# Cross-attention with layer norm, then a top-2 mixture of eight gated experts

A Trainium2 kernel in raw Bass, and a series of changes to it. Each change is traced through the code, then its result is given.

The tensor engine runs the attention of four batches through the PSUM bank fills listed in `FILLS`, and the scalar and vector engines empty them, counted by `act_drained` and `dve_drained`. The expert work follows the list `GROUPS`: batches 2 and 3 go through every expert as dense groups, while the rows of batches 0 and 1 are scattered by expert into `xs_rows` and come back through `xin` as sorted groups of up to two tiles. The experts' weights and activations are split into a high and a low float32r part, the weights by the scalar and Pool engines, and multiplied in three terms. Most of the experts' working buffers have two slots chosen by `k % 2` or `s % 2`. Every engine has its own instruction stream, and counted semaphores order them.

## The inputs

The reference program's inputs, by name, type and shape:

~~~text
x: float32 [4, 256, 256]
ctx_1024: float32 [4, 256, 128]
L0_xattn_Wq: float32 [128, 128]
L0_xattn_bq: float32 [128]
L0_xattn_Wk: float32 [128, 128]
L0_xattn_bk: float32 [128]
L0_ffn_router_gate: float32 [8, 256]
L0_ffn_expert_gate_up: float32 [8, 256, 256]
L0_ffn_expert_down: float32 [8, 128, 256]
~~~

## The kernel

This version passes the check below. Parts that the changes do not touch are left out, as marked.

~~~python
import concourse.bass as bass
from concourse import mybir
from contextlib import ExitStack
def cross_attention_moe_kernel(
    nc: bass.Bass,
    x: bass.AP,
    ctx_feats: bass.AP,
    Wq: bass.AP,
    bq: bass.AP,
    Wk: bass.AP,
    bk: bass.AP,
    router_gate: bass.AP,
    gate_up: bass.AP,
    down: bass.AP,
    out: bass.AP,
):
    f32 = mybir.dt.float32
    f32r = mybir.dt.float32r
    i32 = mybir.dt.int32
    u32 = mybir.dt.uint32
    ALU = mybir.AluOpType
    ACT = mybir.ActivationFunctionType
    AX = mybir.AxisListType
    P = 128
    B, L, N = x.shape
    D = Wq.shape[0]
    E = router_gate.shape[0]
    I = down.shape[1]
    EPS = 1e-5
    NT = N // P
    LT = L // P
    T = B * LT
    SB = 2
    ST = SB * LT
    SLOT_TILES = (2 * ST * P + E * (P - 1)) // P
    SG = (SLOT_TILES + 1) // 2
    GU_LOADS = 4
    EL = E // GU_LOADS
    WARM_UP = 8
    ctx = ExitStack()
    with ctx:
        def sb(name, shape, dt=f32):
            return ctx.enter_context(nc.sbuf_tensor(name, shape, dt))
        def sem(name):
            return ctx.enter_context(nc.semaphore(name))
        xs_rows = nc.dram_tensor("xs_rows", [SLOT_TILES * P, N], f32).ap()
        ys_rows = nc.dram_tensor("ys_rows", [SLOT_TILES * P, N], f32).ap()
        x_sb = sb("x_sb", [P, T, N])
        x1_sb = sb("x1_sb", [P, T, N])
        ctx_sb = sb("ctx_sb", [P, T, D])
        wqk_sb = sb("wqk_sb", [P, 2, D])
        bias_sb = sb("bias_sb", [P, 2])
        gate_sb = sb("gate_sb", [E, N])
        gu_raw = sb("gu_raw", [P, E, NT, 2 * I])
        down_raw = sb("down_raw", [P, E, N])
        W = sb("W", [P, E, 6, N], f32r)
        warm = sb("warm", [P, P])
        ident = sb("ident", [P, P])
        before = sb("before", [P, P])
        ones = sb("ones", [P, P])
        zeros = sb("zeros", [P, N])
        minus_half = sb("minus_half", [P, LT])
        expert_no = sb("expert_no", [P, ST, E], i32)
        expert_id = sb("expert_id", [P, ST, E])
        thr_no = sb("thr_no", [P, E, E, ST], i32)
        thr = sb("thr", [P, E, E, ST])
        tile_no = sb("tile_no", [1, SLOT_TILES, E - 1], i32)
        tile_id = sb("tile_id", [1, SLOT_TILES, E - 1])
        wqkT = sb("wqkT", [P, 2, P])
        gateT = sb("gateT", [P, NT, 2, E], f32r)
        ctxT = sb("ctxT", [P, B, N])
        qT = sb("qT", [P, B, N])
# ... lines 73 to 78 left out
        ln = sb("ln", [P, 2, LT, N])
        lnT = sb("lnT", [P, 2, NT, L])
        neg_max = sb("neg_max", [P, T])
        probs = sb("probs", [P, 2, LT, N])
        denom = sb("denom", [P, T])
        rdenom = sb("rdenom", [P, T])
        probsT = sb("probsT", [P, 2, NT, N])
        stats2 = sb("stats2", [P, T, 6])
        mean_var2 = sb("mean_var2", [P, T, 2])
        var_eps2 = sb("var_eps2", [P, T])
        rstd2 = sb("rstd2", [P, T])
        hs = sb("hs", [P, T, N])
        hsT_hi = sb("hsT_hi", [P, B, NT, L], f32r)
        hsT_lo = sb("hsT_lo", [P, B, NT, L], f32r)
        logits = sb("logits", [P, T, E])
        top = sb("top", [P, T, 8])
# ... lines 95 to 98 left out
        one_e = sb("one_e", [P, T])
        w_top = sb("w_top", [P, T, 2])
        is_top = sb("is_top", [P, 2, T, E])
        w_is_top = sb("w_is_top", [P, 2, T - ST, E])
        scores = sb("scores", [P, T - ST, E])
        chosen = sb("chosen", [P, ST + 1, E])
        over = sb("over", [P, E, E, ST])
        first_tile = sb("first_tile", [P, E])
        place = sb("place", [P, ST, E])
        own_place = sb("own_place", [P, 2, ST, E])
        slot_f = sb("slot_f", [P, 2, ST])
        tile_expert_f = sb("tile_expert_f", [1, SLOT_TILES])
        slot = sb("slot", [P, 2, ST], u32)
        began = sb("began", [1, SLOT_TILES, E - 1])
        tile_expert = sb("tile_expert", [1, SLOT_TILES], i32)
        xin = sb("xin", [P, SLOT_TILES, N])
        xsT_hi = sb("xsT_hi", [P, 2, NT, 2, P], f32r)
        xsT_lo = sb("xsT_lo", [P, 2, NT, 2, P], f32r)
        tanh_g = sb("tanh_g", [P, 2, 2, I])
        gated = sb("gated", [P, 2, 2, I])
        h = sb("h", [P, 2, 2, I])
        hT_hi = sb("hT_hi", [P, 2, 2, P], f32r)
        hT_lo = sb("hT_lo", [P, 2, 2, P], f32r)
        ys = sb("ys", [P, 2, 2, N])
        yg = sb("yg", [P, 2, ST, N])
        part = sb("part", [P, ST, N])
        BANKS = [ctx.enter_context(nc.psum_tensor(f"bank{i}", [P, 512], f32)) for i in range(8)]
        ACC, GU, HT, XT, YS = (0, 1), (2, 3), 4, 5, 6
        x_in = [sem(f"x_in{b}") for b in range(B)]
        ctx_in = [sem(f"ctx_in{b}") for b in range(B)]
        w_in = [sem("wq_in"), sem("wk_in")]
        bias_in = sem("bias_in")
        gate_in = sem("gate_in")
        gu_in = [sem(f"gu_in{i}") for i in range(GU_LOADS)]
        down_in = [sem(f"down_in{i}") for i in range(2)]
# ... lines 134 to 158 left out
        gu_hi_ready = sem("gu_hi_ready")
        gu_lo_ready = sem("gu_lo_ready")
        down_hi_ready = sem("down_hi_ready")
        down_lo_ready = sem("down_lo_ready")
        rows_scattered = sem("rows_scattered")
        xin_in = [sem(f"xin_in{s}") for s in range(SG)]
# ... lines 165 to 169 left out
        gated_ready = sem("gated_ready")
        h_ready = sem("h_ready")
        ht_filled = sem("ht_filled")
        ht_hi_ready = sem("ht_hi_ready")
        ht_lo_ready = sem("ht_lo_ready")
        down_filled = sem("down_filled")
        ys_ready = sem("ys_ready")
        ys_stored = [sem(f"ys_stored{i}") for i in range(2)]
        yg_in = [sem(f"yg_in{j}") for j in range(ST)]
        part_ready = sem("part_ready")
        out_ready = sem("out_ready")
        stored = sem("stored")
        FILLS = ["wq", "wk", "C0", "Q0", "K0", "C1", "E0", "Q1", "K1", "C2", "E1", "X0", "Q2", "K2", "C3", "A0", "E2",
                 "gate", "M0", "X1", "A1", "Q3", "K3", "M1", "E3", "X2", "A2", "H0", "M2", "L0", "H1", "X3", "A3", "L1",
                 "M3", "H2", "R", "L2", "H3", "L3"]
        BESIDE = FILLS.index("A3")
        BANK = {name: i % 8 if i < BESIDE else (5, 6, 7)[i % 3] for i, name in enumerate(FILLS)}
        ACT_READS = ["C0", "Q0", "C1", "Q1", "E0", "C2", "E1", "X0", "Q2", "C3", "A0", "E2", "X1", "A1", "Q3", "E3", "X2",
                     "A2", "X3", "A3"]
        DVE_READS = ["wq", "wk", "K0", "K1", "K2", "gate", "M0", "K3", "M1", "H0", "M2", "L0", "H1", "L1", "M3", "H2", "R",
                     "L2", "H3", "L3"]
        GROUPS = ([("dense", e, 2) for e in range(4)] + [("dense", e, 3) for e in range(4)]
                  + [("sorted", s, None) for s in range(SG)]
                  + [("dense", e, 2) for e in range(4, E)] + [("dense", e, 3) for e in range(4, E)])
        NG = len(GROUPS)
        FIRST_SORTED = GROUPS.index(("sorted", 0, None))
        def filled(name):
            return FILLS.index(name) + 1
        def wait_drained(eng, name):
            if name in DVE_READS:
                eng.wait_ge(dve_drained, DVE_READS.index(name) + 1)
            else:
                eng.wait_ge(act_drained, ACT_READS.index(name) + 1)
        def batch(name):
            return int(name[-1])
        def tiles(b):
            return slice(b * LT, (b + 1) * LT)
        def sorted_tiles(s):
            return min(2, SLOT_TILES - 2 * s)
        def group_tiles(k):
            return sorted_tiles(GROUPS[k][1]) if GROUPS[k][0] == "sorted" else 2
        block = ctx.enter_context(nc.Block())
        @block.sync
        def _(sp):
            def load_x(b):
                sp.dma_start(x_sb[:, tiles(b)], x[b].rearrange("(t q) n -> q t n", q=P)).then_inc(x_in[b], 16)
            def load_ctx(b):
                sp.dma_start(ctx_sb[:, tiles(b)], ctx_feats[b].rearrange("(t q) n -> q t n", q=P)).then_inc(ctx_in[b], 16)
            def load_gu(i):
                es = slice(i * EL, (i + 1) * EL)
                sp.dma_start(gu_raw[:, es], gate_up[es].rearrange("e (k q) f -> q e k f", q=P)).then_inc(gu_in[i], 16)
            def load_down(i):
                es = slice(i * E // 2, (i + 1) * E // 2)
                sp.dma_start(down_raw[:, es], down[es].rearrange("e i n -> i e n")).then_inc(down_in[i], 16)
            load_ctx(0)
            sp.dma_start(wqk_sb[:, 1], Wk).then_inc(w_in[1], 16)
            load_x(0)
            load_ctx(1)
            load_x(1)
            load_ctx(2)
            load_gu(0)
            load_x(2)
            load_ctx(3)
            load_x(3)
            load_gu(1)
            load_down(0)
            load_gu(2)
            load_gu(3)
            load_down(1)
            sp.wait_ge(zeros_ready, 1)
            sp.dma_start(xs_rows.rearrange("(t q) n -> q t n", q=P),
                         zeros[:].rearrange("q (o n) -> q o n", o=1).broadcast_to([P, SLOT_TILES, N])).then_inc(rows_zeroed, 16)
            sp.wait_ge(rows_scattered, 16 * 2 * ST)
            for s in range(SG):
                n = sorted_tiles(s)
                rows = xs_rows[2 * s * P:(2 * s + n) * P]
                sp.dma_start(xin[:, 2 * s:2 * s + n], rows.rearrange("(t q) n -> q t n", q=P)).then_inc(xin_in[s], 16)
            for s in range(SG):
                n = sorted_tiles(s)
                sp.wait_ge(ys_ready, s + 1)
                rows = ys_rows[2 * s * P:(2 * s + n) * P]
                sp.dma_start(rows.rearrange("(t q) n -> q t n", q=P), ys[:, s % 2, 0:n]).then_inc(ys_stored[s % 2], 16)
            for i, b in enumerate(list(range(SB)) + list(range(SB, B))):
                sp.wait_ge(out_ready, i + 1)
                sp.dma_start(out[b].rearrange("(t q) n -> q t n", q=P), x1_sb[:, tiles(b)]).then_inc(stored, 16)
            sp.wait_ge(stored, 16 * B)
        @block.gpsimd
        def _(pool):
# ... lines 258 to 268 left out
            nc.gpsimd.iota(thr_no[:], pattern=[[0, E], [0, E], [P, ST]], base=0,
                           channel_multiplier=0).then_inc(consts, 1)
            nc.gpsimd.iota(tile_no[:], pattern=[[1, SLOT_TILES], [0, E - 1]], base=0,
                           channel_multiplier=0).then_inc(consts, 1)
            def inv_sqrt(b):
                pool.wait_ge(var_ready, b + 1)
                nc.gpsimd.tensor_tensor(rstd[:, tiles(b)], var_eps[:, tiles(b)], minus_half[:], ALU.pow).then_inc(rstd_ready, 1)
            def inv_sqrt2(b):
                pool.wait_ge(var2_ready, b + 1)
                nc.gpsimd.tensor_tensor(rstd2[:, tiles(b)], var_eps2[:, tiles(b)], minus_half[:],
                                        ALU.pow).then_inc(rstd2_ready, 1)
            def gu_lo_part(e):
                pool.wait_ge(gu_hi_ready, e + 1)
                hi = W[:, e, 0:2].rearrange("q k (two i) -> q k two i", two=2)
                lo = W[:, e, 2:4].rearrange("q k (two i) -> q k two i", two=2)
                nc.gpsimd.tensor_tensor(lo, gu_raw[:, e].rearrange("q k (i two) -> q k two i", two=2), hi.bitcast(f32),
                                        ALU.subtract).then_inc(gu_lo_ready, 1)
            def down_split(e):
                if e % (E // 2) == 0:
                    pool.wait_ge(down_in[e // (E // 2)], 16)
                nc.gpsimd.tensor_copy(W[:, e, 4], down_raw[:, e]).then_inc(down_hi_ready, 1)
                pool.wait_ge(down_hi_ready, e + 1)
                nc.gpsimd.tensor_tensor(W[:, e, 5], down_raw[:, e], W[:, e, 4].bitcast(f32),
                                        ALU.subtract).then_inc(down_lo_ready, 1)
            for b in range(B):
                inv_sqrt(b)
# ... lines 295 to 325 left out
        def _(pe):
            def wait_bank_free(i, name):
                upto = FILLS.index(name) if name else len(FILLS)
                earlier = [u for u in FILLS[:upto] if BANK[u] == i]
                if earlier:
                    wait_drained(pe, earlier[-1])
            def att(name):
# ... lines 333 to 336 left out
                if name in ("wq", "wk"):
                    i = "qk".index(name[1])
                    pe.wait_ge(w_in[i], 16)
                    last = nc.tensor.transpose(dst[:, 0:P], wqk_sb[:, i], ident[:])
                elif name[0] == "C":
                    pe.wait_ge(ctx_in[b], 16)
                    for t in range(LT):
                        last = nc.tensor.transpose(dst[:, t * P:(t + 1) * P], ctx_sb[:, b * LT + t], ident[:])
                elif name[0] in "QK":
                    i = "QK".index(name[0])
                    wait_drained(pe, "wq" if i == 0 else "wk")
                    wait_drained(pe, f"C{b}")
                    last = nc.tensor.matmul(dst[:, 0:N], wqkT[:, i], ctxT[:, b], start=True, stop=True)
                elif name[0] == "E":
                    wait_drained(pe, f"Q{b}")
                    wait_drained(pe, f"K{b}")
                    for t in range(NT):
                        last = nc.tensor.matmul(halves[:, t], qT[:, b, t * P:(t + 1) * P], kT[:, b], start=True, stop=True)
                elif name[0] in "XAH":
                    if name[0] == "X":
# ... lines 357 to 364 left out
                    for t in range(LT):
                        for c in range(NT):
                            last = nc.tensor.transpose(halves[:, c, t * P:(t + 1) * P], src[:, t, c * P:(c + 1) * P], ident[:])
                elif name == "gate":
                    pe.wait_ge(gate_in, 16)
                    for c in range(NT):
                        last = nc.tensor.transpose(dst[:, c * E:(c + 1) * E], gate_sb[:, c * P:(c + 1) * P], ident[0:E, 0:E])
                elif name[0] == "M":
                    wait_drained(pe, f"X{b}")
                    wait_drained(pe, f"A{b}")
                    for t in range(LT):
                        for c in range(NT):
                            last = nc.tensor.matmul(halves[:, t], lnT[:, b % 2, c, t * P:(t + 1) * P], probsT[:, b % 2, c],
                                                    start=(c == 0), stop=(c == NT - 1))
                elif name[0] == "L":
                    wait_drained(pe, "gate")
                    pe.wait_ge(hi_ready, b + 1)
                    wait_drained(pe, f"H{b}")
                    for t in range(LT):
                        terms = [(a, c) for a in (hsT_hi, hsT_lo) for c in range(NT)]
                        for i, (a, c) in enumerate(terms):
                            last = nc.tensor.matmul(dst[:, t * 2 * E:(t + 1) * 2 * E], a[:, b, c, t * P:(t + 1) * P],
                                                    gateT[:, c].rearrange("q s e -> q (s e)"),
                                                    start=(i == 0), stop=(i == len(terms) - 1))
                elif name == "R":
                    pe.wait_ge(chosen_ready, 1)
                    last = nc.tensor.matmul(dst[:, 0:(ST + 1) * E], before[:], chosen[:].rearrange("q t e -> q (t e)"),
                                            start=True, stop=False, skip_group_check=True)
                    for i in range(1, ST + 1):
                        last = nc.tensor.matmul(dst[:, i * E:(ST + 1) * E], ones[:],
                                                chosen[:, 0:ST + 1 - i].rearrange("q t e -> q (t e)"),
                                                start=False, stop=(i == ST), skip_group_check=True)
                last.then_inc(att_filled, 1)
            experts = []
            def load_experts():
                pe.wait_ge(tile_expert_ready, 1)
                for i in range(SLOT_TILES):
                    experts.append(pe.value_load(tile_expert[0:1, i:i + 1], min_val=0, max_val=E - 1))
            def expert(k, t):
                kind, n, _ = GROUPS[k]
                return n if kind == "dense" else experts[2 * n + t]
            def transpose_rows(s):
# ... lines 407 to 414 left out
                for t in range(sorted_tiles(s)):
                    for c in range(NT):
                        last = nc.tensor.transpose(dst[:, c, t], xin[:, 2 * s + t, c * P:(c + 1) * P], ident[:])
                last.then_inc(xt_filled, 1)
            def gate_up_group(k):
                kind, n, b = GROUPS[k]
                if k < 2:
                    wait_bank_free(GU[k], None)
                else:
                    pe.wait_ge(h_ready, k - 1)
                if kind == "dense":
                    wait_drained(pe, f"H{b}")
                    pe.wait_ge(hi_ready, b + 1)
                    pe.wait_ge(gu_lo_ready, n + 1)
                else:
                    pe.wait_ge(gu_lo_ready, E)
                    pe.wait_ge(xt_hi_ready, n + 1)
                    pe.wait_ge(xt_lo_ready, n + 1)
                dst = BANKS[GU[k % 2]]
                for t in range(group_tiles(k)):
                    e = expert(k, t)
                    terms = [(lo, half, c) for lo, half in ((0, 1), (0, 0), (1, 0)) for c in range(NT)]
                    for i, (lo, half, c) in enumerate(terms):
# ... lines 438 to 441 left out
                        last = nc.tensor.matmul(dst[:, t * N:(t + 1) * N], a, W[:, e, 2 * half + c],
                                                start=(i == 0), stop=(i == len(terms) - 1))
                last.then_inc(gu_filled, 1)
            def transpose_h(k):
                if k == 0:
                    wait_bank_free(HT, None)
                else:
                    pe.wait_ge(ht_hi_ready, k)
                    pe.wait_ge(ht_lo_ready, k)
                pe.wait_ge(h_ready, k + 1)
                for t in range(group_tiles(k)):
                    last = nc.tensor.transpose(BANKS[HT][:, t * P:(t + 1) * P], h[:, k % 2, t], ident[:])
                last.then_inc(ht_filled, 1)
            def down_group(k):
                kind, n, b = GROUPS[k]
                pe.wait_ge(ht_hi_ready, k + 1)
                pe.wait_ge(ht_lo_ready, k + 1)
                if kind == "dense":
                    pe.wait_ge(down_lo_ready, n + 1)
                    if n == 0:
                        wait_bank_free(ACC[b - SB], None)
                    dst = BANKS[ACC[b - SB]]
                else:
                    pe.wait_ge(down_lo_ready, E)
                    if n == 0:
                        wait_bank_free(YS, None)
# ... lines 468 to 470 left out
                for t in range(group_tiles(k)):
                    e = expert(k, t)
                    for i, (a, part_) in enumerate(((hT_lo, 4), (hT_hi, 5), (hT_hi, 4))):
# ... lines 474 to 477 left out
                        last = nc.tensor.matmul(dst[:, t * N:(t + 1) * N], a[:, k % 2, t], W[:, e, part_],
                                                start=first, stop=end, skip_group_check=True)
                last.then_inc(down_filled, 1)
            pe.wait_ge(warm_ready, 1)
            for _ in range(WARM_UP):
# ... lines 483 to 503 left out
        def _(act):
# ... lines 505 to 509 left out
            def split_gu(e):
                if e % EL == 0:
                    act.wait_ge(gu_in[e // EL], 16)
                hi = W[:, e, 0:2].rearrange("q k (two i) -> q k two i", two=2)
                nc.scalar.copy(hi, gu_raw[:, e].rearrange("q k (i two) -> q k two i", two=2)).then_inc(gu_hi_ready, 1)
            def layernorm(b):
                act.wait_ge(neg_mr_ready, b + 1)
                if b >= 2:
                    act.wait_ge(att_filled, filled(f"X{b - 2}"))
                for t in range(LT):
                    j = b * LT + t
                    nc.scalar.activation(ln[:, b % 2, t], x_sb[:, j], ACT.Identity, bias=neg_mr[:, j:j + 1],
                                         scale=rstd[:, j:j + 1]).then_inc(ln_ready, 1)
# ... lines 523 to 546 left out
            def hs_hi(b):
                act.wait_ge(att_filled, filled(f"H{b}"))
                v = BANKS[BANK[f"H{b}"]][:].rearrange("q (k r) -> q k r", k=NT)
                nc.scalar.copy(hsT_hi[:, b], v).then_inc(hi_ready, 1)
            def gap_exp(i, ts):
                act.wait_ge(gap_ready, i + 1)
                nc.scalar.activation(e_gap[:, ts], gap[:, ts], ACT.Exp).then_inc(egap_ready, 1)
            def tanh(k):
                n = group_tiles(k)
                act.wait_ge(gu_filled, k + 1)
                if k >= 2:
                    act.wait_ge(gated_ready, k - 1)
                g = BANKS[GU[k % 2]][:].rearrange("q (t two i) -> q t two i", t=2, two=2)[:, 0:n, 0]
                nc.scalar.activation(tanh_g[:, k % 2, 0:n], g, ACT.Tanh, scale=0.5).then_inc(tanh_ready, 1)
            def ht_hi(k):
                n = group_tiles(k)
                act.wait_ge(ht_filled, k + 1)
                if k >= 2:
                    act.wait_ge(down_filled, k - 1)
                nc.scalar.copy(hT_hi[:, k % 2, 0:n].rearrange("q t r -> q (t r)"),
                               BANKS[HT][:, 0:n * P]).then_inc(ht_hi_ready, 1)
            def xt_hi(s):
                n = sorted_tiles(s)
                act.wait_ge(xt_filled, s + 1)
                if s >= 2:
                    act.wait_ge(gu_filled, FIRST_SORTED + s - 1)
                v = BANKS[XT][:].rearrange("q (k t r) -> q k t r", k=NT, t=2)[:, :, 0:n]
                nc.scalar.copy(xsT_hi[:, s % 2, :, 0:n], v).then_inc(xt_hi_ready, 1)
            def evict_ys(s):
                n = sorted_tiles(s)
                act.wait_ge(down_filled, FIRST_SORTED + s + 1)
                if s >= 2:
                    act.wait_ge(ys_stored[s % 2], 16 * (s // 2))
                nc.scalar.copy(ys[:, s % 2, 0:n].rearrange("q t n -> q (t n)"), BANKS[YS][:, 0:n * N]).then_inc(ys_ready, 1)
# ... lines 581 to 628 left out
        def _(dve):
            steps = [0]
            def step(ins):
                ins.then_inc(dve_step, 1)
                steps[0] += 1
                dve.wait_ge(dve_step, steps[0])
            def step_on(ins):
                ins.then_inc(dve_step, 1)
                steps[0] += 1
            def joined():
                dve.wait_ge(dve_step, steps[0])
            def mean_and_var(src, b, st, mv, ve, ready):
                for j in range(b * LT, (b + 1) * LT):
                    step_on(nc.vector.bn_stats(st[:, j], src[:, j]))
                joined()
                for j in range(b * LT, (b + 1) * LT):
                    step_on(nc.vector.bn_aggr(mv[:, j], st[:, j]))
                joined()
                nc.vector.tensor_scalar_add(ve[:, tiles(b)], mv[:, tiles(b), 1], EPS).then_inc(ready, 1)
            def stats1(b):
                dve.wait_ge(x_in[b], 16)
                mean_and_var(x_sb, b, stats, mean_var, var_eps, var_ready)
            def neg_mean_rstd(b):
                dve.wait_ge(rstd_ready, b + 1)
                nc.vector.scalar_tensor_tensor(out=neg_mr[:, tiles(b)], in0=mean_var[:, tiles(b), 0], scalar=-1.0,
                                               in1=rstd[:, tiles(b)], op0=ALU.mult, op1=ALU.mult).then_inc(neg_mr_ready, 1)
            def att(name):
# ... lines 656 to 664 left out
                elif name == "gate":
                    dve.wait_ge(att_filled, filled(name))
                    v = src[:, 0:NT * E].rearrange("q (c e) -> q c e", c=NT)
                    step(nc.vector.tensor_copy(gateT[:, :, 0], v))
                    nc.vector.tensor_tensor(gateT[:, :, 1], v, gateT[:, :, 0].bitcast(f32), ALU.subtract).then_inc(dve_drained, 1)
# ... lines 670 to 679 left out
                elif name[0] == "H":
                    dve.wait_ge(hi_ready, b + 1)
                    v = src[:].rearrange("q (k r) -> q k r", k=NT)
                    nc.vector.tensor_tensor(hsT_lo[:, b], v, hsT_hi[:, b].bitcast(f32), ALU.subtract).then_inc(dve_drained, 1)
                elif name[0] == "L":
                    dve.wait_ge(att_filled, filled(name))
                    v = src[:, 0:LT * 2 * E].rearrange("q (t s e) -> q t e s", t=LT, s=2)
                    nc.vector.tensor_reduce(logits[:, tiles(b)], v, AX.X, ALU.add).then_inc(dve_drained, 1)
                    dve.wait_ge(dve_drained, DVE_READS.index(name) + 1)
            def normalise_probs(b):
                dve.wait_ge(exp_ready, LT * (b + 1))
                step(nc.vector.reciprocal(rdenom[:, tiles(b)], denom[:, tiles(b)]))
                for t in range(LT):
                    j = b * LT + t
                    last = nc.vector.tensor_scalar(probs[:, b % 2, t], probs[:, b % 2, t], rdenom[:, j:j + 1], None, ALU.mult)
                last.then_inc(probs_ready, 1)
            def normalise_x1(b):
                dve.wait_ge(rstd2_ready, b + 1)
                for j in range(b * LT, (b + 1) * LT):
                    nc.vector.tensor_scalar(hs[:, j], x1_sb[:, j], mean_var2[:, j, 0:1], rstd2[:, j:j + 1],
                                            ALU.subtract, ALU.mult).then_inc(hs_ready, 1)
            def choose(ts, n):
                for j in range(ts.start, ts.stop):
                    step_on(nc.vector.max(top[:, j], logits[:, j]))
                joined()
                nc.vector.tensor_tensor(gap[:, ts], top[:, ts, 1], top[:, ts, 0], ALU.subtract).then_inc(gap_ready, 1)
                for j in range(ts.start, ts.stop):
                    step_on(nc.vector.max_index(top_no[:, j], top[:, j], logits[:, j]))
                joined()
                step(nc.vector.tensor_copy(top_id[:, ts], top_no[:, ts, 0:2]))
                for r in range(2):
                    step_on(nc.vector.tensor_tensor(is_top[:, r, ts], expert_id[:, 0:n],
                                                    top_id[:, ts, r:r + 1].broadcast_to([P, n, E]), ALU.is_equal))
                joined()
            def weights(i, ts, half):
                dve.wait_ge(egap_ready, i + 1)
                step(nc.vector.tensor_scalar(one_e[:, ts], e_gap[:, ts], 1.0, 1.0 / half, ALU.add, ALU.mult))
                step(nc.vector.reciprocal(w_top[:, ts, 0], one_e[:, ts]))
                step(nc.vector.tensor_tensor(w_top[:, ts, 1], w_top[:, ts, 0], e_gap[:, ts], ALU.mult))
            def route_sorted():
                ts = slice(0, ST)
                choose(ts, ST)
                nc.vector.tensor_tensor(chosen[:, 0:ST], is_top[:, 0, ts], is_top[:, 1, ts], ALU.add).then_inc(chosen_ready, 1)
                weights(0, ts, 1.0)
            def place_rows():
                dve.wait_ge(att_filled, filled("R"))
                cnt = BANKS[BANK["R"]][:, 0:(ST + 1) * E].rearrange("q (t e) -> q t e", t=ST + 1)
                n_e = cnt[:, ST].rearrange("q (o e u) -> q o e u", o=1, u=1).broadcast_to([P, E, E, ST])
                step(nc.vector.tensor_tensor(over[:], n_e, thr[:], ALU.is_gt))
                step(nc.vector.tensor_reduce(first_tile[:], over[:].rearrange("q e f k -> q e (f k)"), AX.X, ALU.add))
                nc.vector.scalar_tensor_tensor(
                    out=place[:], in0=first_tile[:].rearrange("q (o e) -> q o e", o=1).broadcast_to([P, ST, E]),
                    scalar=float(P), in1=cnt[:, 0:ST], op0=ALU.mult, op1=ALU.add).then_inc(dve_drained, 1)
                dve.wait_ge(dve_drained, DVE_READS.index("R") + 1)
                for r in range(2):
                    step_on(nc.vector.tensor_tensor(own_place[:, r], is_top[:, r, 0:ST], place[:], ALU.mult))
                joined()
                step(nc.vector.tensor_reduce(slot_f[:], own_place[:], AX.X, ALU.add))
                nc.vector.tensor_copy(slot[:], slot_f[:]).then_inc(slot_ready, 1)
                step(nc.vector.tensor_tensor(
                    began[:], first_tile[0:1, 1:E].rearrange("q (o e) -> q o e", o=1).broadcast_to([1, SLOT_TILES, E - 1]),
                    tile_id[:], ALU.is_le))
                step(nc.vector.tensor_reduce(tile_expert_f[:], began[:], AX.X, ALU.add))
                nc.vector.tensor_copy(tile_expert[:], tile_expert_f[:]).then_inc(tile_expert_ready, 1)
            def route_dense(i, b):
                ts, ds = tiles(b), slice((b - SB) * LT, (b - SB + 1) * LT)
                choose(ts, LT)
                weights(i, ts, 0.5)
                for r in range(2):
                    step_on(nc.vector.tensor_tensor(w_is_top[:, r, ds], is_top[:, r, ts],
                                                    w_top[:, ts, r:r + 1].broadcast_to([P, LT, E]), ALU.mult))
                joined()
                nc.vector.tensor_tensor(scores[:, ds], w_is_top[:, 0, ds], w_is_top[:, 1, ds], ALU.add).then_inc(scores_ready, 1)
            def xt_lo(s):
                n = sorted_tiles(s)
                dve.wait_ge(xt_hi_ready, s + 1)
                if s >= 2:
                    dve.wait_ge(gu_filled, FIRST_SORTED + s - 1)
                v = BANKS[XT][:].rearrange("q (k t r) -> q k t r", k=NT, t=2)[:, :, 0:n]
                nc.vector.tensor_tensor(xsT_lo[:, s % 2, :, 0:n], v, xsT_hi[:, s % 2, :, 0:n].bitcast(f32),
                                        ALU.subtract).then_inc(xt_lo_ready, 1)
            def make_h(k):
                kind, e, b = GROUPS[k]
                n = group_tiles(k)
                gu = BANKS[GU[k % 2]][:].rearrange("q (t two i) -> q t two i", t=2, two=2)
                dve.wait_ge(tanh_ready, k + 1)
                if k >= 2:
                    dve.wait_ge(h_ready, k - 1)
                nc.vector.scalar_tensor_tensor(out=gated[:, k % 2, 0:n], in0=tanh_g[:, k % 2, 0:n], scalar=1.0, in1=gu[:, 0:n, 0],
                                               op0=ALU.add, op1=ALU.mult).then_inc(gated_ready, 1)
                dve.wait_ge(gated_ready, k + 1)
                if k >= 2:
                    dve.wait_ge(ht_filled, k - 1)
                if kind == "dense":
                    if e == 0:
                        dve.wait_ge(scores_ready, b - SB + 1)
                    for t in range(n):
                        j = (b - SB) * LT + t
                        last = nc.vector.scalar_tensor_tensor(out=h[:, k % 2, t], in0=gated[:, k % 2, t], scalar=scores[:, j, e:e + 1],
                                                              in1=gu[:, t, 1], op0=ALU.mult, op1=ALU.mult)
                else:
                    last = nc.vector.scalar_tensor_tensor(out=h[:, k % 2, 0:n], in0=gated[:, k % 2, 0:n], scalar=0.5,
                                                          in1=gu[:, 0:n, 1], op0=ALU.mult, op1=ALU.mult)
                last.then_inc(h_ready, 1)
            def ht_lo(k):
                n = group_tiles(k)
                dve.wait_ge(ht_hi_ready, k + 1)
                nc.vector.tensor_tensor(hT_lo[:, k % 2, 0:n].rearrange("q t r -> q (t r)"), BANKS[HT][:, 0:n * P],
                                        hT_hi[:, k % 2, 0:n].rearrange("q t r -> q (t r)").bitcast(f32),
                                        ALU.subtract).then_inc(ht_lo_ready, 1)
            def combine(j):
                dve.wait_ge(yg_in[j], 32)
                nc.vector.scalar_tensor_tensor(out=part[:, j], in0=yg[:, 0, j], scalar=w_top[:, j, 0:1], in1=x1_sb[:, j],
                                               op0=ALU.mult, op1=ALU.add).then_inc(part_ready, 1)
                dve.wait_ge(part_ready, j + 1)
                last = nc.vector.scalar_tensor_tensor(out=x1_sb[:, j], in0=yg[:, 1, j], scalar=w_top[:, j, 1:2], in1=part[:, j],
                                                      op0=ALU.mult, op1=ALU.add)
                if j % LT == LT - 1:
                    last.then_inc(out_ready, 1)
                else:
                    step(last)
            def finish(b):
                k = GROUPS.index(("dense", E - 1, b))
                dve.wait_ge(down_filled, k + 1)
                nc.vector.tensor_tensor(x1_sb[:, tiles(b)].rearrange("q t n -> q (t n)"), BANKS[ACC[b - SB]][:],
                                        x1_sb[:, tiles(b)].rearrange("q t n -> q (t n)"), ALU.add).then_inc(out_ready, 1)
# ... lines 806 to 829 left out
            for e in range(E):
                last = nc.vector.memset(thr[:, e, e:E], 1.0e6)
                step_on(last)
            joined()
            att("gate")
# ... lines 835 to 874 left out
_INS = ['x', 'ctx_1024', 'L0_xattn_Wq', 'L0_xattn_bq', 'L0_xattn_Wk', 'L0_xattn_bk',
        'L0_ffn_router_gate', 'L0_ffn_expert_gate_up', 'L0_ffn_expert_down']
_OUTS = [((4, 256, 256), 'float32')]
def kernel(**inputs):
# ... lines 879 to 884 left out
    for name in _INS:
        a = _np.ascontiguousarray(inputs[name])
        arrays[f"in_{name}_dram"] = a
        args.append(nc.dram_tensor(f"in_{name}_dram", a.shape, _mybir.dt.from_np(a.dtype), kind="ExternalInput").ap())
    for i, (shape, dtype) in enumerate(_OUTS):
        dt = _mybir.dt.from_np(_np.dtype(dtype))
        args.append(nc.dram_tensor(f"out_{i}_dram", shape, dt, kind="ExternalOutput").ap())
# ... lines 892 to 896 left out
~~~

## The check

Each version is built for the chip and then run in the instruction-level simulator with its race detector on. The run must end, and the outputs must be finite and agree with the reference within bounds. A version can fail by a data race (a PSUM bank conflict among them), a semaphore race, a deadlock, NaN or inf, wrong values, a read of memory that it has not written, or a refusal by the build. The simulator fills memory that was never written with NaN and refuses most reads of bytes that still belong to an earlier tile.

## Change 1, to the kernel above

~~~diff
--- before.py
+++ after.py
@@ -51,8 +51,10 @@
         wqk_sb = sb("wqk_sb", [P, 2, D])
         bias_sb = sb("bias_sb", [P, 2])
         gate_sb = sb("gate_sb", [E, N])
-        gu_raw = sb("gu_raw", [P, E, NT, 2 * I])
-        down_raw = sb("down_raw", [P, E, N])
+        raw = sb("raw", [P, E * NT * 2 * I + E * N])
+        gu_raw = raw[:, 0:E * NT * 2 * I].rearrange("q (e k f) -> q e k f", e=E, k=NT)
+        down_raw = raw[:, E * NT * 2 * I:].rearrange("q (e n) -> q e n", e=E)
+        xin = raw[:, 0:SLOT_TILES * N].rearrange("q (t n) -> q t n", t=SLOT_TILES)
         W = sb("W", [P, E, 6, N], f32r)
         warm = sb("warm", [P, P])
         ident = sb("ident", [P, P])
@@ -111,7 +113,6 @@
         slot = sb("slot", [P, 2, ST], u32)
         began = sb("began", [1, SLOT_TILES, E - 1])
         tile_expert = sb("tile_expert", [1, SLOT_TILES], i32)
-        xin = sb("xin", [P, SLOT_TILES, N])
         xsT_hi = sb("xsT_hi", [P, 2, NT, 2, P], f32r)
         xsT_lo = sb("xsT_lo", [P, 2, NT, 2, P], f32r)
         tanh_g = sb("tanh_g", [P, 2, 2, I])
@@ -188,9 +189,9 @@
                      "A2", "X3", "A3"]
         DVE_READS = ["wq", "wk", "K0", "K1", "K2", "gate", "M0", "K3", "M1", "H0", "M2", "L0", "H1", "L1", "M3", "H2", "R",
                      "L2", "H3", "L3"]
-        GROUPS = ([("dense", e, 2) for e in range(4)] + [("dense", e, 3) for e in range(4)]
+        GROUPS = ([("dense", e, 2) for e in range(3)] + [("dense", e, 3) for e in range(4)]
                   + [("sorted", s, None) for s in range(SG)]
-                  + [("dense", e, 2) for e in range(4, E)] + [("dense", e, 3) for e in range(4, E)])
+                  + [("dense", e, 2) for e in range(3, E)] + [("dense", e, 3) for e in range(4, E)])
         NG = len(GROUPS)
         FIRST_SORTED = GROUPS.index(("sorted", 0, None))
         def filled(name):
@@ -239,6 +240,8 @@
             sp.wait_ge(zeros_ready, 1)
             sp.dma_start(xs_rows.rearrange("(t q) n -> q t n", q=P),
                          zeros[:].rearrange("q (o n) -> q o n", o=1).broadcast_to([P, SLOT_TILES, N])).then_inc(rows_zeroed, 16)
+            sp.wait_ge(gu_lo_ready, E)
+            sp.wait_ge(down_lo_ready, E)
             sp.wait_ge(rows_scattered, 16 * 2 * ST)
             for s in range(SG):
                 n = sorted_tiles(s)
@@ -698,7 +701,7 @@
                 for j in range(b * LT, (b + 1) * LT):
                     nc.vector.tensor_scalar(hs[:, j], x1_sb[:, j], mean_var2[:, j, 0:1], rstd2[:, j:j + 1],
                                             ALU.subtract, ALU.mult).then_inc(hs_ready, 1)
-            def choose(ts, n):
+            def choose(i, ts, n, half):
                 for j in range(ts.start, ts.stop):
                     step_on(nc.vector.max(top[:, j], logits[:, j]))
                 joined()
@@ -718,7 +721,7 @@
                 step(nc.vector.tensor_tensor(w_top[:, ts, 1], w_top[:, ts, 0], e_gap[:, ts], ALU.mult))
             def route_sorted():
                 ts = slice(0, ST)
-                choose(ts, ST)
+                choose(0, ts, ST, 1.0)
                 nc.vector.tensor_tensor(chosen[:, 0:ST], is_top[:, 0, ts], is_top[:, 1, ts], ALU.add).then_inc(chosen_ready, 1)
                 weights(0, ts, 1.0)
             def place_rows():
@@ -743,7 +746,7 @@
                 nc.vector.tensor_copy(tile_expert[:], tile_expert_f[:]).then_inc(tile_expert_ready, 1)
             def route_dense(i, b):
                 ts, ds = tiles(b), slice((b - SB) * LT, (b - SB + 1) * LT)
-                choose(ts, LT)
+                choose(i, ts, LT, 0.5)
                 weights(i, ts, 0.5)
                 for r in range(2):
                     step_on(nc.vector.tensor_tensor(w_is_top[:, r, ds], is_top[:, r, ts],
~~~

The change puts `gu_raw`, `down_raw` and `xin` into one buffer `raw`, with `xin` over its front, moves one dense group behind the sorted ones, adds two waits on the sync queue and gives `choose` unused parameters. Two things are to be checked: whether every read of the bytes under `xin` ends before its loads start, and whether the waits counted along `GROUPS` fit the new order.

In `raw`, elements 0 to 4095 of a partition are `gu_raw` and 4096 to 6143 are `down_raw`. `xin` takes 15 × 256 = 3840, so it covers experts 0 to 6 and half of expert 7. Each expert is read by the copy in `split_gu`, which adds to `gu_hi_ready`, and by the subtraction in `gu_lo_part`, which waits for `gu_hi_ready` at `e + 1` and adds to `gu_lo_ready`. `sp.wait_ge(gu_lo_ready, E)` therefore stands for eight subtractions and, through their waits, eight copies. The `xin` loads are issued behind it, and the weight loads that feed both counts ahead of it.

Seven dense groups now come first, so `FIRST_SORTED` is 7. `xt_hi(2)` waits for `gu_filled` at 8, which includes sorted group 0, the earlier user of its slot. `evict_ys(0)` waits for `down_filled` at 8, the count of group 7. `finish(2)` finds index 19 and waits for 20. Sorted groups sum in bank 6, batch 2 in bank 0. Both callers of `choose` pass four arguments.

Verdict: it passes the check.

Result: the version passed the check.

## Change 2, on top of change 1

~~~diff
--- before.py
+++ after.py
@@ -116,7 +116,7 @@
         xsT_hi = sb("xsT_hi", [P, 2, NT, 2, P], f32r)
         xsT_lo = sb("xsT_lo", [P, 2, NT, 2, P], f32r)
         tanh_g = sb("tanh_g", [P, 2, 2, I])
-        gated = sb("gated", [P, 2, 2, I])
+        gated = sb("gated", [P, 2, I])
         h = sb("h", [P, 2, 2, I])
         hT_hi = sb("hT_hi", [P, 2, 2, P], f32r)
         hT_lo = sb("hT_lo", [P, 2, 2, P], f32r)
@@ -240,8 +240,6 @@
             sp.wait_ge(zeros_ready, 1)
             sp.dma_start(xs_rows.rearrange("(t q) n -> q t n", q=P),
                          zeros[:].rearrange("q (o n) -> q o n", o=1).broadcast_to([P, SLOT_TILES, N])).then_inc(rows_zeroed, 16)
-            sp.wait_ge(gu_lo_ready, E)
-            sp.wait_ge(down_lo_ready, E)
             sp.wait_ge(rows_scattered, 16 * 2 * ST)
             for s in range(SG):
                 n = sorted_tiles(s)
@@ -766,9 +764,7 @@
                 n = group_tiles(k)
                 gu = BANKS[GU[k % 2]][:].rearrange("q (t two i) -> q t two i", t=2, two=2)
                 dve.wait_ge(tanh_ready, k + 1)
-                if k >= 2:
-                    dve.wait_ge(h_ready, k - 1)
-                nc.vector.scalar_tensor_tensor(out=gated[:, k % 2, 0:n], in0=tanh_g[:, k % 2, 0:n], scalar=1.0, in1=gu[:, 0:n, 0],
+                nc.vector.scalar_tensor_tensor(out=gated[:, 0:n], in0=tanh_g[:, k % 2, 0:n], scalar=1.0, in1=gu[:, 0:n, 0],
                                                op0=ALU.add, op1=ALU.mult).then_inc(gated_ready, 1)
                 dve.wait_ge(gated_ready, k + 1)
                 if k >= 2:
@@ -778,10 +774,10 @@
                         dve.wait_ge(scores_ready, b - SB + 1)
                     for t in range(n):
                         j = (b - SB) * LT + t
-                        last = nc.vector.scalar_tensor_tensor(out=h[:, k % 2, t], in0=gated[:, k % 2, t], scalar=scores[:, j, e:e + 1],
+                        last = nc.vector.scalar_tensor_tensor(out=h[:, k % 2, t], in0=gated[:, t], scalar=scores[:, j, e:e + 1],
                                                               in1=gu[:, t, 1], op0=ALU.mult, op1=ALU.mult)
                 else:
-                    last = nc.vector.scalar_tensor_tensor(out=h[:, k % 2, 0:n], in0=gated[:, k % 2, 0:n], scalar=0.5,
+                    last = nc.vector.scalar_tensor_tensor(out=h[:, k % 2, 0:n], in0=gated[:, 0:n], scalar=0.5,
                                                           in1=gu[:, 0:n, 1], op0=ALU.mult, op1=ALU.mult)
                 last.then_inc(h_ready, 1)
             def ht_lo(k):
~~~

The change gives `gated` one slot instead of two, drops a `h_ready` wait in `make_h`, and drops the sync queue's waits on `gu_lo_ready` and `down_lo_ready`. Two things are to be checked: whether each write of `gated` is ordered after the previous group's reads of it, and whether the `rows_scattered` wait orders the `xin` loads after all reads of the `raw` bytes they overwrite.

`gated` is now `[P, 2, I]`, 256 elements shared by all groups. In `make_h(0)` two instructions read it, one per tile, and the second adds to `h_ready`. `make_h(1)` writes all 256 elements after `dve.wait_ge(tanh_ready, k + 1)`. That count comes from `tanh(1)`, which waits for `gu_filled` at 2, and `gate_up_group(1)` takes the `k < 2` branch with `wait_bank_free(GU[k], None)`. `h_ready` is not in this chain. `gated_ready` reports group 0's write, not its reads, so group 1's write is unordered against them.

The sync queue holds a second fault. Load `s` = 4 writes elements 2048 to 2559 of `raw`, the weights that `gu_lo_part(4)` reads. The end of that read is counted by `gu_lo_ready`, whereas `rows_scattered` counts scatters into `xs_rows`. That load needs 128 increments from eight scatters and stands behind four loads. The write of `gated` in group 1 waits for none of these loads, and either race alone fails the check.

Verdict: it fails with a data race.

Result: the version failed with a data race.

~~~text
RaceCondition: Single-core race (core 0)
WRITE(gated) without proper synchronization with prior op READ(gated) which is DVE instruction #142, but this WRITE is only synchronized with DVE instructions through #141.
Prior Instruction I-2455 : DVE TensorScalarPtr wait:S[scores_ready]>=1 out=[dt.float32@h_set:[[512, 128], [1, 128]]] in=[dt.float32@gated_set:[[256, 128], [1, 128]], dt.float32@scores_set:[[32, 128], [1, 1]], dt.float32@bank2_set+128:[[512, 128], [1, 128]]] op0=AluOpType.mult reverse0=False op1=AluOpType.mult reverse1=False apply_transpose=False is_tensor_scalar_addr=False is_scalar_tensor_tensor=True is_tensor_tensor_scan=False negate_second_output=False 
[cut]
~~~

## Change 3, on top of change 1

~~~diff
--- before.py
+++ after.py
@@ -116,7 +116,7 @@
         xsT_hi = sb("xsT_hi", [P, 2, NT, 2, P], f32r)
         xsT_lo = sb("xsT_lo", [P, 2, NT, 2, P], f32r)
         tanh_g = sb("tanh_g", [P, 2, 2, I])
-        gated = sb("gated", [P, 2, 2, I])
+        gated = sb("gated", [P, 2, I])
         h = sb("h", [P, 2, 2, I])
         hT_hi = sb("hT_hi", [P, 2, 2, P], f32r)
         hT_lo = sb("hT_lo", [P, 2, 2, P], f32r)
@@ -766,9 +766,7 @@
                 n = group_tiles(k)
                 gu = BANKS[GU[k % 2]][:].rearrange("q (t two i) -> q t two i", t=2, two=2)
                 dve.wait_ge(tanh_ready, k + 1)
-                if k >= 2:
-                    dve.wait_ge(h_ready, k - 1)
-                nc.vector.scalar_tensor_tensor(out=gated[:, k % 2, 0:n], in0=tanh_g[:, k % 2, 0:n], scalar=1.0, in1=gu[:, 0:n, 0],
+                nc.vector.scalar_tensor_tensor(out=gated[:, 0:n], in0=tanh_g[:, k % 2, 0:n], scalar=1.0, in1=gu[:, 0:n, 0],
                                                op0=ALU.add, op1=ALU.mult).then_inc(gated_ready, 1)
                 dve.wait_ge(gated_ready, k + 1)
                 if k >= 2:
@@ -778,10 +776,10 @@
                         dve.wait_ge(scores_ready, b - SB + 1)
                     for t in range(n):
                         j = (b - SB) * LT + t
-                        last = nc.vector.scalar_tensor_tensor(out=h[:, k % 2, t], in0=gated[:, k % 2, t], scalar=scores[:, j, e:e + 1],
+                        last = nc.vector.scalar_tensor_tensor(out=h[:, k % 2, t], in0=gated[:, t], scalar=scores[:, j, e:e + 1],
                                                               in1=gu[:, t, 1], op0=ALU.mult, op1=ALU.mult)
                 else:
-                    last = nc.vector.scalar_tensor_tensor(out=h[:, k % 2, 0:n], in0=gated[:, k % 2, 0:n], scalar=0.5,
+                    last = nc.vector.scalar_tensor_tensor(out=h[:, k % 2, 0:n], in0=gated[:, 0:n], scalar=0.5,
                                                           in1=gu[:, 0:n, 1], op0=ALU.mult, op1=ALU.mult)
                 last.then_inc(h_ready, 1)
             def ht_lo(k):
~~~

The change gives `gated` one slot instead of two and drops the wait on `h_ready` that preceded its write in `make_h`. Two things are to be checked: whether each write of `gated` is ordered after the previous group's reads of it, and whether the remaining waits order the reuse of each slot of `h` and `tanh_g`.

`make_h(0)` writes `gated`, waits for `gated_ready` at 1, and then reads it with two instructions, one per tile; the second adds to `h_ready`. `make_h(1)` writes the same 256 elements after one wait, `dve.wait_ge(tanh_ready, k + 1)`. `tanh(1)` gives that count after `gu_filled` at 2, and `gate_up_group(1)` waits for its bank through `wait_bank_free(GU[k], None)`, for `H2`, for `hi_ready` and for `gu_lo_ready`. No link of this chain needs `h_ready` at 1. The Trainium skill's page "VectorE: DVE Perf Modes" calls the drain between two vector instructions a start-to-start gap and not a data-visibility fence, so queue order does not supply the wait. Group 1's write of `gated` races with group 0's reads.

The other slots hold. `tanh(k)` waits for `gated_ready` at `k - 1`, so group `k - 2` has finished with its slot of `tanh_g`. `dve.wait_ge(ht_filled, k - 1)` places each write of `h` after the transposes of group `k - 2`. Only `gated`, with one slot left, needs group `k - 1` and lacks it.

Verdict: it fails with a data race.

Result: the version failed with a data race.

~~~text
RaceCondition: Single-core race (core 0)
WRITE(gated) without proper synchronization with prior op READ(gated) which is DVE instruction #142, but this WRITE is only synchronized with DVE instructions through #141.
Prior Instruction I-2457 : DVE TensorScalarPtr wait:S[scores_ready]>=1 out=[dt.float32@h_set:[[512, 128], [1, 128]]] in=[dt.float32@gated_set:[[256, 128], [1, 128]], dt.float32@scores_set:[[32, 128], [1, 1]], dt.float32@bank2_set+128:[[512, 128], [1, 128]]] op0=AluOpType.mult reverse0=False op1=AluOpType.mult reverse1=False apply_transpose=False is_tensor_scalar_addr=False is_scalar_tensor_tensor=True is_tensor_tensor_scan=False negate_second_output=False 
[cut]
~~~

## Change 4, on top of change 1

~~~diff
--- before.py
+++ after.py
@@ -189,9 +189,9 @@
                      "A2", "X3", "A3"]
         DVE_READS = ["wq", "wk", "K0", "K1", "K2", "gate", "M0", "K3", "M1", "H0", "M2", "L0", "H1", "L1", "M3", "H2", "R",
                      "L2", "H3", "L3"]
-        GROUPS = ([("dense", e, 2) for e in range(3)] + [("dense", e, 3) for e in range(4)]
+        GROUPS = ([("dense", e, 2) for e in range(4)] + [("dense", e, 3) for e in range(4)]
                   + [("sorted", s, None) for s in range(SG)]
-                  + [("dense", e, 2) for e in range(3, E)] + [("dense", e, 3) for e in range(4, E)])
+                  + [("dense", e, 2) for e in range(4, E)] + [("dense", e, 3) for e in range(4, E)])
         NG = len(GROUPS)
         FIRST_SORTED = GROUPS.index(("sorted", 0, None))
         def filled(name):
~~~

The change moves the dense group of expert 3 for batch 2 back ahead of the sorted groups, so that `FIRST_SORTED` becomes 8. Two things are to be checked: whether the waits and bank choices counted along `GROUPS` fit this order on every engine, and whether the loads into `xin` still start after the last reads of the `gu_raw` bytes beneath it.

Groups 0 to 3 are batch 2, groups 4 to 7 batch 3, groups 8 to 15 the sorted ones and 16 to 23 the remaining experts. `xt_hi(2)` and `xt_lo(2)` wait for `gu_filled` at 8 + 2 - 1 = 9, which includes sorted group 0, the earlier user of slot 0. `evict_ys(0)` waits for `down_filled` at 9, the count of group 8. `tanh_g`, `gated`, `h` and the `GU` banks go by `k % 2`, with waits that name group `k - 2`. `finish(2)` finds index 19 and waits for 20. Sorted groups sum in bank 6, so bank 0 keeps batch 2 between groups 3 and 16. The counts fit.

`xin` covers 3840 of the 4096 elements of `gu_raw`. `gu_lo_part(e)` counts by expert, not by group: it follows the copy through `gu_hi_ready` and adds one to `gu_lo_ready`. `sp.wait_ge(gu_lo_ready, E)` still precedes the loads, so all eight experts have been read twice. The groups themselves take weights from `W`, so no later read of raw weights meets the loaded rows.

Verdict: it passes the check.

Result: the version passed the check.

## Change 5, on top of change 1

~~~diff
--- before.py
+++ after.py
@@ -113,6 +113,7 @@
         slot = sb("slot", [P, 2, ST], u32)
         began = sb("began", [1, SLOT_TILES, E - 1])
         tile_expert = sb("tile_expert", [1, SLOT_TILES], i32)
+        xin = sb("xin", [P, SLOT_TILES, N])
         xsT_hi = sb("xsT_hi", [P, 2, NT, 2, P], f32r)
         xsT_lo = sb("xsT_lo", [P, 2, NT, 2, P], f32r)
         tanh_g = sb("tanh_g", [P, 2, 2, I])
~~~

The change allocates a buffer `xin` of its own, on a line after the one that binds `xin` to a view of `raw`. Two things are to be checked: whether the loads on the sync queue and the reads in `transpose_rows` name the same bytes, and whether SBUF holds this buffer beside `raw` and all the others.

The name `xin` is first bound to `raw[:, 0:SLOT_TILES * N]` and then, by the new line, to a buffer of its own. The functions of the engines stand below both bindings and use the second. The sync queue loads `xin[:, 2 * s:2 * s + n]`, and `transpose_rows` reads `xin[:, 2 * s + t, c * P:(c + 1) * P]` with `t` below `sorted_tiles(s)`. Both name the same `sorted_tiles(s)` tiles from `2 * s` on. The loads no longer write into `raw`, which now receives only the weight loads. The waits for `gu_lo_ready` and `down_lo_ready` remain on the sync queue; they only place the loads later.

Per partition `raw` takes 6144 × 4 = 24576 bytes and the new buffer 15 × 256 × 4 = 15360, together 39936. The kernel at the top allots 16384 to `gu_raw`, 8192 to `down_raw` and 15360 to `xin`, the same sum, and the change leaves the size of every other buffer alone. SBUF therefore holds this set.

Verdict: it passes the check.

Result: the version passed the check.
